# A change to a kernel

A Trainium2 kernel in raw Bass for eight cores. Each change is traced through the code before it is run; then its result is given, and at the end why.

## The inputs

From the reference program:

~~~python
kernel_name = 'mk_flamingo_gated_d1_seqx_r2_fdb9d1'
~~~

The reference program's inputs, by name, type and shape, before any split over the cores:

~~~text
x: float32 [2, 1024, 2048]
ctx_4096: float32 [2, 2048, 2048]
g_xattn: float32 [1]
g_ffn: float32 [1]
L0_xattn_x1_scale: float32 [1]
L0_xattn_x1_zp: float32 [1]
L0_xattn_x2_scale: float32 [1]
L0_xattn_x2_zp: float32 [1]
L0_ffn_qweight: int32 [8, 2048, 64]
L0_ffn_lut4: float32 [2048, 16]
L0_ffn_lut8: float32 [2048, 256]
L0_ffn_bias: float32 [2048]
~~~

## The kernel

This version passes the check below. Parts that the changes do not touch are left out, as marked.

~~~python
import numpy as np
import concourse.bass as bass
from concourse import mybir
from contextlib import ExitStack
F32 = mybir.dt.float32
F16 = mybir.dt.float16
I32 = mybir.dt.int32
I16 = mybir.dt.int16
U8 = mybir.dt.uint8
ALU = mybir.AluOpType
ACT = mybir.ActivationFunctionType
AX = mybir.AxisListType
P = 128
CORES, B, S, D = 8, 2, 1024, 2048
TOK = 512
COLS = 1024
NT = TOK // P
KT = D // P
NC = 512
CH = D // NC
KP = 4
PIECES = KT // KP
OT = COLS // P
UNITS = 2 * OT
UI = D // 2
HALVES = 2 * NT
ROWS = 4
BANKS = 4
FILL = 4
WORDS = D // 32
LEVELS = 16
LEAVES = LEVELS // 2
SELECTS = LEAVES - 1
LAST = UNITS - 1
BATCHES = OT // 2
EPS = 1e-5
MID = 128.0
BIT0_AFTER = (1, 5, 9)
PAIRS = ((0, 1), (2, 3))
ORDER = ([(0, t) for t in range(NT)] + [(1, t) for t in range(NT)] + [(c, t) for pair in PAIRS for c in (2, 3) for t in pair])
POOL_ROWS = (1, 3, 5, 7)
ROWS_AFTER = {(5, 7): (1,), (6, 3): (3,), (7, 2): (5,), (7, 4): (7,)}
Y_BANKS = 2
AHEAD = 3
PAIRED = 4
TOP = 1024.0
TOP_WORD = float(np.array([0x64006400], np.int32).view(np.float32)[0])
QUAD = 32
FILL_AFTER = {8: 7, 10: 8, 13: 9, 16: 10, 19: 11, 22: 12, 24: 13, 26: 14, 28: 15}
SUBTRACT_AFTER = {half + 1: m for half, m in FILL_AFTER.items() if m != UNITS - 1}
X1_AFTER = {0: (0, 1), 2: (2, 3), 4: (4, 5), 5: (6, 7)}
X1_OUT_AFTER = {5: (0, 1), 6: (2, 3), 7: (4, 5), 8: (6, 7)}
EARLY = 12
Y_AFTER = {6: 0, 7: 1, 9: 2, 10: 3, 12: 4, 13: 5}
NSCALE = 1024.0
BITS = 0x01010101
LEAF_ORDER = ((0, 0), (1, 1), (3, 2), (2, 3), (5, 4), (7, 5), (6, 6), (4, 7))
def act_leaves(n):
    return (0, 3) if n >= 8 else (0,) if n == 0 else ()
def pool_leaves(n):
    return [i for i, _ in LEAF_ORDER if i not in act_leaves(n)]
def act_made(n, i):
    return sum(len(act_leaves(m)) for m in range(n)) + act_leaves(n)[::-1].index(i) + 1
def pool_made(n, i):
    return sum(len(pool_leaves(m)) for m in range(n)) + pool_leaves(n).index(i) + 1
class Count:
    def __init__(self):
        self.n = 0
    def tick(self):
        self.n += 1
        return self.n
def build(nc, x, ctx, par6, qplanes, lut4, bias, out):
    es = ExitStack()
    with es:
        def sb(name, shape, dt):
            return es.enter_context(nc.sbuf_tensor(name, shape, dt))
        def pb(name, shape, dt):
            return es.enter_context(nc.psum_tensor(name, shape, dt))
        def sem(name):
            return es.enter_context(nc.semaphore(name))
        x_v = x.rearrange("(t p) d -> t p d", p=P)
        ctx_v = ctx.rearrange("(k p) n -> p k n", p=P)
        q_v = qplanes.rearrange("(t p) b w -> p t (b w)", p=P)
        xs = sb("xs", [P, NT, D], F32)
# ... lines 85 to 95 left out
        q1T = q1_area[:, :].bitcast(F16).rearrange("p (t k m) -> p t k m", t=NT, k=KT)
# ... lines 97 to 114 left out
        ones = sb("ones", [P, NC], F16)
        c1m = sb("c1m", [P, 2, P], F16)
        cz = sb("cz", [P, NC], F16)
        r_hl = sb("r_hl", [P, NC], F16)
        st1 = sb("st1", [P, NT, 4, 6], F32)
        sums = sb("sums", [P, NT, CH], F32)
        squares = sb("squares", [P, NT], F32)
        unread = sb("unread", [P, D], U8)
        shift = sb("shift", [P, NT], F32)
        mean2 = sb("mean2", [P, NT], F32)
        ln = sb("ln", [P, 4, NT], F32)
        NEG_VAR, ROOT, HALF, GAIN = range(4)
        off = sb("off", [P, NT], F32)
        INV, ERR, RSTD, MEAN_R, SQ_EPS, SUM = range(6)
# ... lines 129 to 135 left out
        acc = pb("acc", [P, 4, NC], F32)
        acc_half = acc[:, :, :].bitcast(F16)
        tp = pb("tp", [P, 2, NC], F32)
        mk = pb("mk", [P, 1024], I32)
        mk_words = mk[:, 0:768].rearrange("p (b s w) -> p b s w", b=3, s=4)
        mk_bytes = mk[:, 0:768].bitcast(U8).rearrange("p (b n) -> p b n", b=3)
        bit_of = mk[:, 768:776]
        lnp = mk[:, 784:784 + 6 * NT].bitcast(F32).rearrange("p (a t) -> p a t", a=6)
        mv1 = mk[:, 816:816 + 2 * NT].bitcast(F32).rearrange("p (t m) -> p t m", m=2)
        par_in, lut_in, bias_in = sem("par_in"), sem("lut_in"), sem("bias_in")
        qw_in = [sem(f"qw_in{g}") for g in range(2)]
        x_in = [sem(f"x_in{t}") for t in range(NT)]
        ctx_in = [sem(f"ctx_in{j}") for j in range(PIECES)]
        dve_done = sem("dve_done")
        bits_set = sem("bits_set")
# ... lines 151 to 153 left out
        var_ready, root_ready, ln_ready = sem("var_ready"), sem("root_ready"), sem("ln_ready")
        row_scaled = sem("row_scaled")
        top_ready, rows_topped, slots_topped = sem("top_ready"), sem("rows_topped"), sem("slots_topped")
        cz_ready, r_full, r_hi, r_rest, r_lo = sem("cz_ready"), sem("r_full"), sem("r_hi"), sem("r_rest"), sem("r_lo")
        q1_full, q1_out = sem("q1_full"), sem("q1_out")
# ... lines 159 to 162 left out
        a_done, x1_added, x1_squared = sem("a_done"), sem("x1_added"), sem("x1_squared")
        shift_ready = sem("shift_ready")
# ... lines 165 to 169 left out
        def select_parts(n):
            return (slice(0, UI // 2), slice(UI // 2, UI)) if n == LAST else (slice(0, UI),)
        def w_blocks(n, v, e):
            k = 8 * (n % 2)
            return wT(n // 2)[:, k + v.start:k + v.stop, e]
        def w_banks(v):
            return tp[:, :, :].rearrange("p v (k m) -> p (v k) m", m=P)[:, v]
        def first_leaf(n):
            return leaf[:, 0] if n % AHEAD == 0 else leaf0[:, n % AHEAD - 1]
        def wT(o):
            return wT_lower[:, o] if o < OT // 2 else wT_upper[:, o - OT // 2]
        def nth(c, t):
            return ORDER.index((c, t)) + 1
        def bank(c, t):
            return acc[:, t] if c < 2 else acc[:, 2 * (c - 2) + t % 2]
        def q1_bank(n):
            return acc_half[:, n if n < BANKS else 2 + n % 2]
        def n_banks(n):
            pair = tp[:, :, :] if n % 2 else acc[:, 2 * (n // ROWS):2 * (n // ROWS) + 2]
            return pair.rearrange("p v (s m) -> p (v s) m", m=P)
        def row_slot(n):
            return rown[:, n % 2 if n < ROWS else n % ROWS]
        def n_part(n, e, s=slice(0, 8)):
            t, u = n // 2, n % 2
            return nT[:, :, e, t * P:(t + 1) * P].rearrange("p (s u) m -> p u s m", u=2)[:, u, s]
# ... lines 195 to 200 left out
        def _(sp):
            sp.dma_start(par[:, :], par6.partition_broadcast(P)).then_inc(par_in, 16)
            sp.dma_start(lut[:, :, :], lut4.rearrange("(t p) v -> p t v", p=P)).then_inc(lut_in, 16)
            def load_planes(g):
                sp.dma_start(qw[:, g % 2].rearrange("p t b w -> p t (b w)"), q_v[:, 2 * g:2 * g + 2]).then_inc(qw_in[g % 2], 16)
            def load_ctx(c, j):
                if c:
                    sp.wait_ge(ctx_scaled, PIECES * (c - 1) + j + 1)
                sp.dma_start(ctx_st[:, j], ctx_v[:, j * KP:(j + 1) * KP, c * NC:(c + 1) * NC]).then_inc(ctx_in[j], 16)
            load_planes(0)
            for t in range(NT):
                sp.dma_start(xs[:, t], x_v[t]).then_inc(x_in[t], 16)
                if t == 1:
                    load_ctx(0, 0)
            for j in range(1, PIECES):
                load_ctx(0, j)
            sp.dma_start(bia[:, :], bias.rearrange("(t p) -> p t", p=P), allow_slow_non_contiguous=True).then_inc(bias_in, 16)
            load_planes(1)
            for c in range(1, CH):
                for j in range(PIECES):
                    load_ctx(c, j)
            for g in range(2, BATCHES):
                sp.wait_ge(masks_made, 4 * (g - 1))
                sp.wait_ge(b0_ready, g - 1)
                load_planes(g)
            for o in range(OT):
                if o < len(Y_AFTER):
                    sp.wait_ge(y_ready, o + 1)
                else:
                    sp.wait_ge(y_last, o - len(Y_AFTER) + 1)
                sp.dma_start(out[o * P:(o + 1) * P, :], o_st[:, o % 2]).then_inc(out_done[o % 2], 16)
            for s in range(2):
                sp.wait_ge(out_done[s], 16 * (OT // 2))
        @block.gpsimd
        def _(pool):
            G = nc.gpsimd
# ... lines 237 to 248 left out
            def leaf_made(n, i):
                freed = dict(LEAF_ORDER)[i]
                if i == 0:
                    if n >= AHEAD:
                        pool.wait_ge(w_full, 2 * (n - AHEAD) + 2)
                elif n:
                    pool.wait_ge(selected, SELECTS * (n - 1) + freed)
                G.tensor_scalar(leaf[:, i] if i else first_leaf(n), b0_bytes(n), lutd[:, n // 2, i:i + 1],
                                lut[:, n // 2, 2 * i:2 * i + 1], ALU.mult, ALU.add).then_inc(pool_leaf_made, 1)
            def leaves(n):
                pool.wait_ge(b0_ready, n // 4 + 1)
                for a, i in enumerate(pool_leaves(n)):
                    leaf_made(n, i)
                    for m in ROWS_AFTER.get((n, a), ()):
                        n_rows(m)
            def n_rows(n):
                t, u = n // 2, n % 2
                pool.wait_ge(ln_ready, 3 + t // 2)
                if n < ROWS:
                    pool.wait_ge(a_done, nth(CH - 1, 1))
                    if n >= 2:
                        pool.wait_ge(n_full, n - 1)
                else:
                    pool.wait_ge(a_done, len(ORDER))
                    pool.wait_ge(n_full, ROWS)
                G.tensor_scalar(row_slot(n), xs[:, t, u * UI:(u + 1) * UI], lnx[:, 0, t:t + 1], lnx[:, 1, t:t + 1],
                                ALU.mult, ALU.add).then_inc(n_scaled[1], 1)
            def out_add(o):
                pool.wait_ge(y_scaled, o + 1)
                pool.wait_ge(x1_out, o + 1)
                G.tensor_tensor(o_st[:, o % 2], o_st[:, o % 2], x1T[:, o // 2, o % 2], ALU.add).then_inc(y_ready, 1)
            def zero_points():
                pool.wait_ge(der_ready, 1)
                pool.wait_ge(ones_ready, 1)
                G.tensor_scalar(c1m[:, 0], ones[:, 0:P], der[:, C1:C1 + 1], 0.0, ALU.mult, ALU.add).then_inc(cm_hi, 1)
                G.tensor_scalar(cz[:, :], ones[:, :], der[:, CZP:CZP + 1], 0.0, ALU.mult, ALU.add).then_inc(cz_ready, 1)
                pool.wait_ge(cm_hi, 1)
                G.tensor_scalar(c1m[:, 1], c1m[:, 0], -1.0, der[:, C1:C1 + 1], ALU.mult, ALU.add).then_inc(cm_ready, 1)
            pool.wait_ge(lut_ready, 1)
            leaves(0)
            zero_points()
# ... lines 290 to 295 left out
        def _(act):
            A = nc.scalar
            def root(n, t):
                act.wait_ge(var_ready, n if n < 3 else 2 * n - 2)
                A.activation(ln[:, ROOT, t], ln[:, NEG_VAR, t], ACT.Sqrt, scale=-1.0).then_inc(root_ready, 1)
            def leaves(n):
                if n >= UNITS:
                    return
                act.wait_ge(b0_ready, n // 4 + 1)
                for i in act_leaves(n)[::-1]:
                    if i == 0 and n >= AHEAD:
                        act.wait_ge(w_full, 2 * (n - AHEAD) + 2)
                    if i:
                        act.wait_ge(selected, SELECTS * (n - 1) + dict(LEAF_ORDER)[i])
                    A.activation(first_leaf(n) if i == 0 else leaf[:, i], b0_bytes(n), ACT.Identity,
                                 bias=lut[:, n // 2, 2 * i:2 * i + 1], scale=lutd[:, n // 2, i:i + 1]).then_inc(act_leaf_made, 1)
            def top_slot(s):
                act.wait_ge(top_ready, 1)
                A.activation(top_slots[:, s], top[:, 0:1].broadcast_to([P, 2048]), ACT.Copy).then_inc(slots_topped, 1)
            def scale(t):
                if t == 0:
                    act.wait_ge(rows_topped, 2)
                act.wait_ge(ln_ready, t // 2 + 1)
                A.activation(rowq_bytes[:, t, :, 0], xs[:, t], ACT.Relu, bias=lq[:, 1, t:t + 1],
                             scale=lq[:, 0, t:t + 1]).then_inc(row_scaled, 1)
            def q1_copy(n):
                t, h = n // 2, n % 2
                act.wait_ge(q1_full, n + 1)
                A.activation(q1T[:, t, 8 * h:8 * h + 8].rearrange("p k m -> p (k m)"), q1_bank(n), ACT.Copy,
                             bias=-(MID + TOP)).then_inc(q1_out, 1)
            def r_high():
                act.wait_ge(r_full, 1)
                A.activation(r_hl[:, :], tp[:, 0], ACT.Identity, bias=der[:, KC1:KC1 + 1]).then_inc(r_hi, 1)
            def r_low():
                act.wait_ge(r_rest, 1)
                low = slice(2 * QUAD, P)
                A.activation(r_hl[low, :], tp[low, 0], ACT.Identity, bias=der[low, KC1:KC1 + 1]).then_inc(r_lo, 1)
            def ctx_scale(c, j):
                act.wait_ge(ctx_in[j], 16 * (c + 1))
                if c == 0:
                    act.wait_ge(slots_topped, 2)
                if c == 1:
                    act.wait_ge(q1_full, HALVES)
                if c >= 2:
                    act.wait_ge(a_done, NT * (c - 1))
                A.activation(q2_bytes[:, c % 2, j * KP:(j + 1) * KP, :, 0], ctx_st[:, j], ACT.Relu, bias=par[:, Z2:Z2 + 1],
                             scale=der[:, RS2:RS2 + 1]).then_inc(ctx_scaled, 1)
            def x1_square(t):
                act.wait_ge(shift_ready, 2)
                act.wait_ge(x1_added, nth(CH - 1, t))
                if t:
                    act.wait_ge(x1_squared, t)
                A.activation(unread[:, :], xs[:, t], ACT.Square, bias=shift[:, t:t + 1], accum_out=squares[:, t:t + 1]).then_inc(x1_squared, 1)
            def w_high(n, v=slice(0, 8)):
                act.wait_ge(w_full, 2 * n + v.stop // 4)
                A.activation(w_blocks(n, v, 0), w_banks(v), ACT.Copy).then_inc(w_hi, (v.stop - v.start) // 4)
            def w_low(n, v=slice(0, 8)):
                act.wait_ge(w_rest, 2 * n + v.stop // 4)
                A.activation(w_blocks(n, v, 1), w_banks(v), ACT.Copy).then_inc(w_out, (v.stop - v.start) // 4)
# ... lines 355 to 367 left out
            def y_scale(o):
                act.wait_ge(f_done, o + 1)
                if o >= 2:
                    act.wait_ge(out_done[o % 2], 16 * (o // 2))
                A.activation(o_st[:, o % 2], acc[:, o % Y_BANKS], ACT.Copy, scale=ro[:, 0, o:o + 1]).then_inc(y_scaled, 1)
            def x1_copy(o):
                act.wait_ge(x1_full, o + 1)
                A.activation(x1T[:, o // 2, o % 2], acc[:, Y_BANKS + o % 2], ACT.Identity, bias=ro[:, 1, o:o + 1]).then_inc(x1_out, 1)
            def n_rows(n):
                t, u = n // 2, n % 2
                act.wait_ge(ln_ready, 3 + t // 2)
                if n < ROWS:
                    act.wait_ge(a_done, nth(CH - 1, 1))
                    if n >= 2:
                        act.wait_ge(n_full, n - 1)
                else:
                    act.wait_ge(a_done, len(ORDER))
                    act.wait_ge(n_full, ROWS)
                A.activation(row_slot(n), xs[:, t, u * UI:(u + 1) * UI], ACT.Identity, bias=lnx[:, 1, t:t + 1],
                             scale=lnx[:, 0, t:t + 1]).then_inc(n_scaled[0], 1)
            def n_high(n):
                act.wait_ge(n_full, n + 1)
                A.activation(n_part(n, 0), n_banks(n), ACT.Copy).then_inc(n_hi, 1)
            def n_low(n):
                act.wait_ge(n_rest, n + 1)
                A.activation(n_part(n, 1), n_banks(n), ACT.Copy).then_inc(n_lo, 1)
# ... lines 394 to 396 left out
            top_slot(1)
            act.wait_ge(lut_ready, 1)
            leaves(0)
            root(1, slice(0, 2))
            ctx_scale(0, 0)
            scale(0)
            scale(1)
            q1_copy(0)
            q1_copy(1)
            root(2, slice(2, 4))
            q1_copy(2)
            q1_copy(3)
            scale(2)
            ctx_scale(0, 1)
            scale(3)
            for n in range(4, HALVES):
                q1_copy(n)
            ctx_scale(0, 2)
            r_high()
            ctx_scale(0, 3)
            r_low()
            for j in range(PIECES):
                ctx_scale(1, j)
            ctx_scale(2, 0)
            w_high(0)
            ctx_scale(2, 1)
            w_low(0)
            ctx_scale(2, 2)
            ctx_scale(2, 3)
            ctx_scale(3, 0)
            w_high(1)
            ctx_scale(3, 1)
            w_low(1)
            ctx_scale(3, 2)
            ctx_scale(3, 3)
            x1_square(0)
            w_high(2)
            x1_square(1)
            w_low(2)
            root(3, slice(0, 2))
            w_high(3)
            n_rows(0)
            w_low(3)
            n_high(0)
            n_rows(2)
            n_high(1)
# ... lines 443 to 445 left out
            n_high(3)
            n_low(2)
            n_low(3)
            x1_square(2)
            x1_square(3)
            root(4, slice(2, 4))
            w_high(4)
            n_rows(4)
            w_low(4)
            n_rows(6)
            n_high(4)
            n_high(5)
# ... lines 458 to 472 left out
        def _(dve):
            V = nc.vector
            own = Count()
            def after(v):
                dve.wait_ge(dve_done, v)
            def step(inst):
                inst.then_inc(dve_done, 1)
                return own.tick()
            def col(i):
                return der[:, i:i + 1]
# ... lines 483 to 520 left out
            def tanh_used():
                dve.wait_ge(tanh_ready, 1)
                after(step(V.tensor_scalar(col(TFN), col(TF), 1.0 / NSCALE, None, ALU.mult)))
                a = step(V.tensor_scalar(ro[:, 0], rmax[:, 3], col(TFN), None, ALU.mult))
                after(a)
                V.tensor_tensor(col(ALPHA), col(SS), col(TX), ALU.mult).then_inc(der_ready, 1)
            def bit0(g):
                dve.wait_ge(qw_in[g % 2], 16 * (g // 2 + 1))
                if g >= 2:
                    n = 4 * (g - 1) - 1
                    dve.wait_ge(pool_leaf_made, pool_made(n, pool_leaves(n)[-1]))
                    dve.wait_ge(act_leaf_made, sum(len(act_leaves(m)) for m in range(n + 1)))
                low = bit_of[:, 0:1].rearrange("p (t w) -> p t w", t=1).broadcast_to([P, 2, WORDS])
                for s in range(8):
                    i = V.scalar_tensor_tensor(b0[:, g % 2, :, s], qw[:, g % 2, :, 0], s, low, ALU.logical_shift_right, ALU.bitwise_and)
                    if s < 7:
                        step(i)
                    else:
                        i.then_inc(b0_ready, 1)
            def unit(n):
                o, h = n // 2, n % 2
                if n:
                    dve.wait_ge(selected, SELECTS * n)
                words = qw[:, (o // 2) % 2, o % 2:o % 2 + 1, 1:4].rearrange("p a b w -> p b a w").broadcast_to([P, 3, 4, WORDS])
                bits = bit_of[:, 4 * h:4 * h + 4].rearrange("p (a s c) -> p a s c", a=1, c=1).broadcast_to([P, 3, 4, WORDS])
                V.tensor_tensor(mk_words[:, :, :, :], words, bits, ALU.bitwise_and).then_inc(masks_made, 1)
                dve.wait_ge(masks_made, n + 1)
                yield
                L = [first_leaf(n), *(leaf[:, i] for i in range(1, LEAVES))]
                for v, part in enumerate(select_parts(n)):
                    yield from tree(n, L, part, SELECTS * (n + v))
            def tree(n, L, part, before):
# ... lines 553 to 576 left out
                yield
            def some(steps):
                for _ in range(steps):
                    next(selects)
            def units():
                for n in range(UNITS):
                    yield from unit(n)
                    if n in BIT0_AFTER:
                        bit0(1 + BIT0_AFTER.index(n))
            def x_stats(t):
                dve.wait_ge(x_in[t], 16)
                for j in range(4):
                    a = step(V.bn_stats(st1[:, t, j], xs[:, t, j * NC:(j + 1) * NC]))
                after(a)
                step(V.bn_aggr(mv1[:, t], st1[:, t].rearrange("p a n -> p (a n)")))
            def root_of(n, t, between=lambda: None):
                between()
                dve.wait_ge(root_ready, n)
                after(step(V.reciprocal(lnp[:, INV, t], ln[:, ROOT, t])))
                after(step(V.tensor_tensor(ln[:, HALF, t], ln[:, NEG_VAR, t], lnp[:, INV, t], ALU.mult)))
                after(step(V.tensor_tensor(lnp[:, ERR, t], ln[:, HALF, t], lnp[:, INV, t], ALU.mult)))
                after(step(V.tensor_scalar(ln[:, GAIN, t], lnp[:, ERR, t], 0.5, 1.5, ALU.mult, ALU.add)))
                after(step(V.tensor_tensor(lnp[:, RSTD, t], ln[:, GAIN, t], lnp[:, INV, t], ALU.mult)))
            def normal_q1(n, t, between=lambda: None):
                after(own.n)
                V.tensor_scalar(ln[:, NEG_VAR, t], mv1[:, t, 1], -1.0, -EPS, ALU.mult, ALU.add).then_inc(var_ready, 1)
                V.tensor_scalar(shift[:, t], mv1[:, t, 0], -1.0, None, ALU.mult).then_inc(shift_ready, 1)
                dve.wait_ge(shift_ready, n)
                root_of(n, t, between)
                step(V.tensor_scalar(lq[:, 0, t], lnp[:, RSTD, t], col(RS1), None, ALU.mult))
                after(step(V.tensor_tensor(lnp[:, MEAN_R, t], shift[:, t], lnp[:, RSTD, t], ALU.mult)))
                V.tensor_scalar(lq[:, 1, t], lnp[:, MEAN_R, t], col(RS1), par[:, Z1:Z1 + 1], ALU.mult, ALU.add).then_inc(ln_ready, 1)
            def x1_add(c, t):
                dve.wait_ge(a_done, nth(c, t))
                v = xs[:, t, c * NC:(c + 1) * NC]
                V.scalar_tensor_tensor(v, bank(c, t), col(ALPHA), v, ALU.mult, ALU.add,
                                       accum_out=sums[:, t, c:c + 1]).then_inc(x1_added, 1)
            def x1_chunk(c, tiles=range(NT)):
                for t in tiles:
                    x1_add(c, t)
            def mean_n(pair):
                t = slice(pair[0], pair[-1] + 1)
                dve.wait_ge(x1_added, nth(CH - 1, pair[-1]))
                after(step(V.tensor_reduce(lnp[:, SUM, t], sums[:, t, :], AX.X, ALU.add)))
                step(V.tensor_scalar(mean2[:, t], lnp[:, SUM, t], 1.0 / D, None, ALU.mult))
                step(V.scalar_tensor_tensor(off[:, t], lnp[:, SUM, t], 1.0 / D, shift[:, t], ALU.mult, ALU.add))
            def normal_n(n, pair, between):
                t = slice(pair[0], pair[-1] + 1)
                dve.wait_ge(x1_squared, pair[-1] + 1)
                after(step(V.tensor_scalar(lnp[:, SQ_EPS, t], squares[:, t], 1.0 / D, EPS, ALU.mult, ALU.add)))
                for m in pair:
                    V.scalar_tensor_tensor(ln[:, NEG_VAR, m:m + 1], off[:, m:m + 1], off[:, m:m + 1], lnp[:, SQ_EPS, m:m + 1],
                                           ALU.mult, ALU.subtract).then_inc(var_ready, 1)
                dve.wait_ge(var_ready, 2 * n - 2)
                root_of(n, t, between)
                step(V.tensor_scalar(lnx[:, 0, t], lnp[:, RSTD, t], NSCALE, None, ALU.mult))
                after(step(V.tensor_tensor(lnp[:, MEAN_R, t], mean2[:, t], lnp[:, RSTD, t], ALU.mult)))
                V.tensor_scalar(lnx[:, 1, t], lnp[:, MEAN_R, t], -NSCALE, None, ALU.mult).then_inc(ln_ready, 1)
            selects = units()
            bit0(0)
            tanh_used()
            x_stats(0)
            x_stats(1)
            normal_q1(1, slice(0, 2))
            some(2)
            x_stats(2)
            x_stats(3)
            normal_q1(2, slice(2, 4), lambda: some(1))
            some(5)
            some(8)
            some(2)
            x1_chunk(0)
            some(6)
            x1_chunk(1, PAIRS[0])
            dve.wait_ge(bias_in, 16)
            step(V.tensor_scalar(ro[:, 1], bia[:, :], col(TF), None, ALU.mult))
            some(5)
            x1_chunk(1, PAIRS[1])
            some(3)
            x1_chunk(2, PAIRS[0])
            some(4)
            x1_chunk(3, PAIRS[0])
            some(1)
            mean_n(PAIRS[0])
            some(2)
            normal_n(3, PAIRS[0], lambda: some(1))
            x1_chunk(2, PAIRS[1])
            some(5)
            x1_chunk(3, PAIRS[1])
            some(1)
            mean_n(PAIRS[1])
            some(2)
            normal_n(4, PAIRS[1], lambda: some(1))
            for _ in selects:
                pass
            for o in range(len(Y_AFTER), OT):
                dve.wait_ge(f_done, o + 1)
                dve.wait_ge(x1_out, o + 1)
                dve.wait_ge(out_done[o % 2], 16 * (o // 2))
                V.scalar_tensor_tensor(o_st[:, o % 2], acc[:, o % Y_BANKS], ro[:, 0, o:o + 1], x1T[:, o // 2, o % 2],
                                       ALU.mult, ALU.add).then_inc(y_last, 1)
        @block.tensor
        def _(pe):
            T = nc.tensor
            def q1_fill(n):
                pe.wait_ge(row_scaled, n // 2 + 1)
                if n >= BANKS:
                    pe.wait_ge(q1_out, 3 if n == 4 else 4 if n == 5 else n - 1)
                for k in range(KT // 2):
                    last = T.transpose(q1_bank(n)[:, k * P:(k + 1) * P], rowq[:, n, k * P:(k + 1) * P], ident[:, :])
                last.then_inc(q1_full, 1)
            def row_sums():
                pe.wait_ge(q1_out, HALVES)
                for k in range(KT):
                    last = T.matmul(tp[:, 0], ones[:, 0:P], q1T[:, :, k], start=k == 0, stop=k == KT - 1)
                last.then_inc(r_full, 1)
            def r_subtract():
                pe.wait_ge(r_hi, 1)
                T.matmul(tp[:, 0], negative[:, :], r_hl[:, :], start=False, stop=True, skip_group_check=True).then_inc(r_rest, 1)
            def w_fill(n, halves=range(2)):
                for v in halves:
                    pe.wait_ge(selected, SELECTS * (n + 1 + (v if n == LAST else 0)))
                    if n == 0:
                        pe.wait_ge(r_lo, 1)
                    elif n == PAIRED:
                        pe.wait_ge(n_lo, 4)
                    elif n == PAIRED + 1:
                        pe.wait_ge(n_lo, 8)
                    if n:
                        pe.wait_ge(w_out, 2 * (n - 1) + v + 1)
                    for k in range(4):
                        last = T.matmul(tp[:, v, k * P:(k + 1) * P], first_leaf(n)[:, (4 * v + k) * P:(4 * v + k + 1) * P],
                                        ident32[:, :], start=k == 0, stop=True, is_transpose=True, skip_group_check=True)
                    last.then_inc(w_full, 1)
            def w_subtract(n, halves=range(2)):
                for v in halves:
                    pe.wait_ge(w_hi, 2 * n + (v + 1 if n == LAST else 2))
                    T.matmul(tp[:, v].rearrange("p (k m) -> p k m", m=P), negative[:, :], w_blocks(n, slice(4 * v, 4 * v + 4), 0),
                             start=False, stop=True, skip_group_check=True).then_inc(w_rest, 1)
            def n_fill(n):
                by = n in POOL_ROWS
                pe.wait_ge(n_scaled[by], sum((m in POOL_ROWS) == by for m in range(n + 1)))
                if n == 1:
                    pe.wait_ge(w_out, 2 * PAIRED)
                elif n == 5:
                    pe.wait_ge(w_out, 2 * PAIRED + 2)
                elif n % ROWS == 0:
                    pe.wait_ge(x1_added, nth(2 + n // ROWS, 3))
                else:
                    pe.wait_ge(n_lo, n - 1)
                rows = row_slot(n).rearrange("p (t s) -> p s t", s=8)
                for i in range(2 * FILL):
                    last = T.matmul(n_banks(n)[:, i], rows[:, i], ident32[:, :], start=i % FILL == 0, stop=True,
                                    is_transpose=True, skip_group_check=True)
                last.then_inc(n_full, 1)
            def n_subtract(n):
                pe.wait_ge(n_hi, n + 1)
                for v in range(2):
                    part = slice(FILL * v, FILL * v + FILL)
                    last = T.matmul(n_banks(n)[:, part], negative[:, :], n_part(n, 0, part), start=False, stop=True, skip_group_check=True)
                last.then_inc(n_rest, 1)
            def x1_fill(o):
                side = acc[:, Y_BANKS + o % 2]
                if o >= 2:
                    pe.wait_ge(x1_out, o - 1)
                for t in range(NT):
                    last = T.transpose(side[:, t * P:(t + 1) * P], xs[:, t, o * P:(o + 1) * P], ident32[:, :])
                last.then_inc(x1_full, 1)
            def off_middle(c, tiles):
                for t in tiles:
                    for e in range(2):
                        for k in range(KT):
                            T.matmul(bank(c, t), c1m[:, e], q2[:, c % 2, k], start=False, stop=False)
            def x1_piece(c, j, tiles):
                pe.wait_ge(ctx_scaled, PIECES * c + j + 1)
                if j == 0:
                    if c == 0:
                        pe.wait_ge(q1_out, 4 if tiles[0] == 0 else HALVES)
                    elif c == 1:
                        pe.wait_ge(x1_added, nth(0, tiles[-1]))
                    elif tiles[0] == 0:
                        pe.wait_ge(x1_added, nth(1, 1 + 2 * (c - 2)))
                    else:
                        pe.wait_ge(x1_added, nth(c, 1))
                if j == PIECES - 1:
                    if c == 0 and tiles[0] == 0:
                        pe.wait_ge(cm_ready, 1)
                        pe.wait_ge(cz_ready, 1)
                        pe.wait_ge(r_lo, 1)
                    with pe.If(off_mid > 0):
                        off_middle(c, tiles)
                    pe.end_ifs()
                for t in tiles:
                    if j == PIECES - 1:
                        T.matmul(bank(c, t), r_hl[:, t * P:(t + 1) * P], cz[:, :], start=False, stop=False)
                    for k in range(j * KP, (j + 1) * KP):
                        last = T.matmul(bank(c, t), q1T[:, t, k], q2[:, c % 2, k], start=k == 0, stop=k == KT - 1)
                    if j == PIECES - 1:
                        last.then_inc(a_done, 1)
            def ffn_pair(n, pair):
                o, h = n // 2, n % 2
                m = slice(pair[0] * P, (pair[-1] + 1) * P)
                pe.wait_ge(n_lo, 4 if pair[0] == 0 else 8)
                pe.wait_ge(w_out, 2 * n + 2)
                for k in range(8 * h, 8 * h + 8):
# ... lines 782 to 785 left out
                if h == 1 and pair[0]:
                    last.then_inc(f_done, 1)
            def ffn(n):
                o, h = n // 2, n % 2
# ... lines 790 to 792 left out
                for v in range(2):
# ... lines 794 to 803 left out
                    if h == 1 and v == 1:
                        last.then_inc(f_done, 1)
                    if n == LAST and v == 0:
                        w_subtract(LAST, (1,))
# ... lines 808 to 813 left out
            pe.wait_ge(flag_ready, 1)
            off_mid = pe.value_load(flag[0:1, 0:1], min_val=0, max_val=1)
            p0, p1 = PAIRS
            for n in range(4):
                q1_fill(n)
            x1_piece(0, 0, p0)
            for n in range(4, HALVES):
                q1_fill(n)
            x1_piece(0, 1, p0)
            x1_piece(0, 0, p1)
            x1_piece(0, 1, p1)
            row_sums()
            x1_piece(0, 2, p0)
            x1_piece(0, 2, p1)
            r_subtract()
# ... lines 829 to 835 left out
            w_subtract(0)
            x1_piece(1, 2, p1)
            x1_piece(1, 3, p1)
            x1_piece(2, 0, p0)
            x1_piece(2, 1, p0)
            w_fill(1)
            x1_piece(2, 2, p0)
            x1_piece(2, 3, p0)
            x1_piece(3, 0, p0)
            w_subtract(1)
            x1_piece(3, 1, p0)
            x1_piece(3, 2, p0)
            x1_piece(3, 3, p0)
            x1_piece(2, 0, p1)
            w_fill(2)
            x1_piece(2, 1, p1)
            x1_piece(2, 2, p1)
            w_subtract(2)
            x1_piece(2, 3, p1)
            x1_piece(3, 0, p1)
            w_fill(3)
            x1_piece(3, 1, p1)
            w_subtract(3)
            x1_piece(3, 2, p1)
            n_fill(0)
            x1_piece(3, 3, p1)
            n_fill(1)
            n_subtract(0)
            n_fill(2)
            n_subtract(1)
            n_fill(3)
            n_subtract(2)
# ... lines 868 to 887 left out
                    w_subtract(5 + n // 2)
                for o in X1_AFTER.get(n, ()):
                    x1_fill(o)
            for n in range(PAIRED, UNITS):
                ffn(n)
                for o in X1_AFTER.get(n, ()):
                    x1_fill(o)
def declare_and_build(nc):
    def given(name, shape, dt=F32):
        return nc.dram_tensor(name, shape, dt, kind="ExternalInput").ap()
    x = given("x", (TOK, D))
    ctx = given("ctx", (D, D))
    par6 = given("par6", (6,))
    planes = given("planes", (COLS, 4, WORDS), I32)
    lut4 = given("lut4", (COLS, LEVELS))
    bias = given("bias", (COLS,))
    out = nc.dram_tensor("out", (COLS, TOK), F32, kind="ExternalOutput").ap()
    build(nc, x, ctx, par6, planes, lut4, bias, out)
# ... lines 906 to 912 left out
    lut4, bias = np.asarray(L0_ffn_lut4), np.asarray(L0_ffn_bias)
# ... lines 914 to 918 left out
        def own_first(a, axis):
            return np.roll(a, -h * (a.shape[axis] // 2), axis)
# ... lines 921 to 935 left out
~~~

## The check

Each version is built for the chip and then run in the instruction-level simulator with its race detector on. The run must end, and the outputs must be finite and agree with the reference within bounds. A version can fail by a data race, a semaphore race, a deadlock, NaN or inf, wrong values, a read of memory that it has not written, or a refusal by the build. The simulator fills memory that was never written with NaN and refuses most reads of bytes that still belong to an earlier tile.

## Change 1, to the kernel above

~~~diff
--- before.py
+++ after.py
@@ -37,6 +37,7 @@
 MID = 128.0
 BIT0_AFTER = (1, 5, 9)
 PAIRS = ((0, 1), (2, 3))
+Q1_BANKS = (2, 3, 4, 5, 2, 5, 3, 5)
 ORDER = ([(0, t) for t in range(NT)] + [(1, t) for t in range(NT)] + [(c, t) for pair in PAIRS for c in (2, 3) for t in pair])
 POOL_ROWS = (1, 3, 5, 7)
 ROWS_AFTER = {(5, 7): (1,), (6, 3): (3,), (7, 2): (5,), (7, 4): (7,)}
@@ -46,8 +47,9 @@
 TOP = 1024.0
 TOP_WORD = float(np.array([0x64006400], np.int32).view(np.float32)[0])
 QUAD = 32
-FILL_AFTER = {8: 7, 10: 8, 13: 9, 16: 10, 19: 11, 22: 12, 24: 13, 26: 14, 28: 15}
+FILL_AFTER = {9: 8, 12: 9, 15: 10, 18: 11, 20: 12, 23: 13, 25: 14, 28: 15}
 SUBTRACT_AFTER = {half + 1: m for half, m in FILL_AFTER.items() if m != UNITS - 1}
+SQUARES = tuple((t, part) for pair in PAIRS for part in range(2) for t in pair)
 X1_AFTER = {0: (0, 1), 2: (2, 3), 4: (4, 5), 5: (6, 7)}
 X1_OUT_AFTER = {5: (0, 1), 6: (2, 3), 7: (4, 5), 8: (6, 7)}
 EARLY = 12
@@ -56,7 +58,7 @@
 BITS = 0x01010101
 LEAF_ORDER = ((0, 0), (1, 1), (3, 2), (2, 3), (5, 4), (7, 5), (6, 6), (4, 7))
 def act_leaves(n):
-    return (0, 3) if n >= 8 else (0,) if n == 0 else ()
+    return (0, 3) if n >= 9 else (0,) if n == 0 else ()
 def pool_leaves(n):
     return [i for i, _ in LEAF_ORDER if i not in act_leaves(n)]
 def act_made(n, i):
@@ -118,7 +120,8 @@
         r_hl = sb("r_hl", [P, NC], F16)
         st1 = sb("st1", [P, NT, 4, 6], F32)
         sums = sb("sums", [P, NT, CH], F32)
-        squares = sb("squares", [P, NT], F32)
+        squares = sb("squares", [P, 2, NT], F32)
+        square_rest = sb("square_rest", [P, NT], F32)
         unread = sb("unread", [P, D], U8)
         shift = sb("shift", [P, NT], F32)
         mean2 = sb("mean2", [P, NT], F32)
@@ -136,6 +139,7 @@
         acc = pb("acc", [P, 4, NC], F32)
         acc_half = acc[:, :, :].bitcast(F16)
         tp = pb("tp", [P, 2, NC], F32)
+        tp_half = tp[:, :, :].bitcast(F16)
         mk = pb("mk", [P, 1024], I32)
         mk_words = mk[:, 0:768].rearrange("p (b s w) -> p b s w", b=3, s=4)
         mk_bytes = mk[:, 0:768].bitcast(U8).rearrange("p (b n) -> p b n", b=3)
@@ -144,7 +148,7 @@
         mv1 = mk[:, 816:816 + 2 * NT].bitcast(F32).rearrange("p (t m) -> p t m", m=2)
         par_in, lut_in, bias_in = sem("par_in"), sem("lut_in"), sem("bias_in")
         qw_in = [sem(f"qw_in{g}") for g in range(2)]
-        x_in = [sem(f"x_in{t}") for t in range(NT)]
+        x_in = [[sem(f"x_in{t}_{h}") for h in range(2)] for t in range(NT)]
         ctx_in = [sem(f"ctx_in{j}") for j in range(PIECES)]
         dve_done = sem("dve_done")
         bits_set = sem("bits_set")
@@ -183,7 +187,8 @@
         def bank(c, t):
             return acc[:, t] if c < 2 else acc[:, 2 * (c - 2) + t % 2]
         def q1_bank(n):
-            return acc_half[:, n if n < BANKS else 2 + n % 2]
+            v = Q1_BANKS[n]
+            return acc_half[:, v] if v < BANKS else tp_half[:, v - BANKS]
         def n_banks(n):
             pair = tp[:, :, :] if n % 2 else acc[:, 2 * (n // ROWS):2 * (n // ROWS) + 2]
             return pair.rearrange("p v (s m) -> p (v s) m", m=P)
@@ -209,7 +214,9 @@
                 sp.dma_start(ctx_st[:, j], ctx_v[:, j * KP:(j + 1) * KP, c * NC:(c + 1) * NC]).then_inc(ctx_in[j], 16)
             load_planes(0)
             for t in range(NT):
-                sp.dma_start(xs[:, t], x_v[t]).then_inc(x_in[t], 16)
+                for h in range(2):
+                    half = slice(h * UI, (h + 1) * UI)
+                    sp.dma_start(xs[:, t, half], x_v[t][:, half]).then_inc(x_in[t][h], 16)
                 if t == 1:
                     load_ctx(0, 0)
             for j in range(1, PIECES):
@@ -263,7 +270,7 @@
                         n_rows(m)
             def n_rows(n):
                 t, u = n // 2, n % 2
-                pool.wait_ge(ln_ready, 3 + t // 2)
+                pool.wait_ge(ln_ready, 4 + t // 2)
                 if n < ROWS:
                     pool.wait_ge(a_done, nth(CH - 1, 1))
                     if n >= 2:
@@ -296,7 +303,7 @@
         def _(act):
             A = nc.scalar
             def root(n, t):
-                act.wait_ge(var_ready, n if n < 3 else 2 * n - 2)
+                act.wait_ge(var_ready, n if n < 4 else 2 * n - 3)
                 A.activation(ln[:, ROOT, t], ln[:, NEG_VAR, t], ACT.Sqrt, scale=-1.0).then_inc(root_ready, 1)
             def leaves(n):
                 if n >= UNITS:
@@ -315,7 +322,7 @@
             def scale(t):
                 if t == 0:
                     act.wait_ge(rows_topped, 2)
-                act.wait_ge(ln_ready, t // 2 + 1)
+                act.wait_ge(ln_ready, min(t, 2) + 1)
                 A.activation(rowq_bytes[:, t, :, 0], xs[:, t], ACT.Relu, bias=lq[:, 1, t:t + 1],
                              scale=lq[:, 0, t:t + 1]).then_inc(row_scaled, 1)
             def q1_copy(n):
@@ -324,7 +331,7 @@
                 A.activation(q1T[:, t, 8 * h:8 * h + 8].rearrange("p k m -> p (k m)"), q1_bank(n), ACT.Copy,
                              bias=-(MID + TOP)).then_inc(q1_out, 1)
             def r_high():
-                act.wait_ge(r_full, 1)
+                act.wait_ge(r_full, 2)
                 A.activation(r_hl[:, :], tp[:, 0], ACT.Identity, bias=der[:, KC1:KC1 + 1]).then_inc(r_hi, 1)
             def r_low():
                 act.wait_ge(r_rest, 1)
@@ -340,12 +347,14 @@
                     act.wait_ge(a_done, NT * (c - 1))
                 A.activation(q2_bytes[:, c % 2, j * KP:(j + 1) * KP, :, 0], ctx_st[:, j], ACT.Relu, bias=par[:, Z2:Z2 + 1],
                              scale=der[:, RS2:RS2 + 1]).then_inc(ctx_scaled, 1)
-            def x1_square(t):
-                act.wait_ge(shift_ready, 2)
-                act.wait_ge(x1_added, nth(CH - 1, t))
-                if t:
-                    act.wait_ge(x1_squared, t)
-                A.activation(unread[:, :], xs[:, t], ACT.Square, bias=shift[:, t:t + 1], accum_out=squares[:, t:t + 1]).then_inc(x1_squared, 1)
+            def x1_square(t, part):
+                act.wait_ge(shift_ready, 3)
+                act.wait_ge(x1_added, nth(CH - 1 if part else CH - 2, t))
+                v = slice((CH - 1) * NC, D) if part else slice(0, (CH - 1) * NC)
+                if t or part:
+                    act.wait_ge(x1_squared, SQUARES.index((t, part)))
+                A.activation(unread[:, v], xs[:, t, v], ACT.Square, bias=shift[:, t:t + 1],
+                             accum_out=squares[:, part, t:t + 1]).then_inc(x1_squared, 1)
             def w_high(n, v=slice(0, 8)):
                 act.wait_ge(w_full, 2 * n + v.stop // 4)
                 A.activation(w_blocks(n, v, 0), w_banks(v), ACT.Copy).then_inc(w_hi, (v.stop - v.start) // 4)
@@ -375,7 +384,7 @@
                 A.activation(x1T[:, o // 2, o % 2], acc[:, Y_BANKS + o % 2], ACT.Identity, bias=ro[:, 1, o:o + 1]).then_inc(x1_out, 1)
             def n_rows(n):
                 t, u = n // 2, n % 2
-                act.wait_ge(ln_ready, 3 + t // 2)
+                act.wait_ge(ln_ready, 4 + t // 2)
                 if n < ROWS:
                     act.wait_ge(a_done, nth(CH - 1, 1))
                     if n >= 2:
@@ -397,20 +406,23 @@
             top_slot(1)
             act.wait_ge(lut_ready, 1)
             leaves(0)
-            root(1, slice(0, 2))
-            ctx_scale(0, 0)
+            root(1, slice(0, 1))
             scale(0)
-            scale(1)
+            root(2, slice(1, 2))
             q1_copy(0)
             q1_copy(1)
-            root(2, slice(2, 4))
+            ctx_scale(0, 0)
+            scale(1)
             q1_copy(2)
             q1_copy(3)
+            root(3, slice(2, 4))
             scale(2)
             ctx_scale(0, 1)
+            q1_copy(4)
+            q1_copy(5)
             scale(3)
-            for n in range(4, HALVES):
-                q1_copy(n)
+            q1_copy(6)
+            q1_copy(7)
             ctx_scale(0, 2)
             r_high()
             ctx_scale(0, 3)
@@ -418,25 +430,27 @@
             for j in range(PIECES):
                 ctx_scale(1, j)
             ctx_scale(2, 0)
+            ctx_scale(2, 1)
             w_high(0)
-            ctx_scale(2, 1)
+            ctx_scale(2, 2)
             w_low(0)
-            ctx_scale(2, 2)
             ctx_scale(2, 3)
+            w_high(1)
             ctx_scale(3, 0)
-            w_high(1)
+            w_low(1)
             ctx_scale(3, 1)
-            w_low(1)
+            x1_square(0, 0)
+            x1_square(1, 0)
             ctx_scale(3, 2)
+            w_high(2)
             ctx_scale(3, 3)
-            x1_square(0)
-            w_high(2)
-            x1_square(1)
             w_low(2)
-            root(3, slice(0, 2))
+            x1_square(0, 1)
+            x1_square(1, 1)
             w_high(3)
+            w_low(3)
+            root(4, slice(0, 2))
             n_rows(0)
-            w_low(3)
             n_high(0)
             n_rows(2)
             n_high(1)
@@ -446,12 +460,14 @@
             n_high(3)
             n_low(2)
             n_low(3)
-            x1_square(2)
-            x1_square(3)
-            root(4, slice(2, 4))
+            x1_square(2, 0)
+            x1_square(3, 0)
+            x1_square(2, 1)
+            x1_square(3, 1)
             w_high(4)
+            root(5, slice(2, 4))
+            w_low(4)
             n_rows(4)
-            w_low(4)
             n_rows(6)
             n_high(4)
             n_high(5)
@@ -583,12 +599,13 @@
                     yield from unit(n)
                     if n in BIT0_AFTER:
                         bit0(1 + BIT0_AFTER.index(n))
-            def x_stats(t):
-                dve.wait_ge(x_in[t], 16)
-                for j in range(4):
+            def x_stats(t, h):
+                dve.wait_ge(x_in[t][h], 16)
+                for j in range(2 * h, 2 * h + 2):
                     a = step(V.bn_stats(st1[:, t, j], xs[:, t, j * NC:(j + 1) * NC]))
-                after(a)
-                step(V.bn_aggr(mv1[:, t], st1[:, t].rearrange("p a n -> p (a n)")))
+                if h == 1:
+                    after(a)
+                    step(V.bn_aggr(mv1[:, t], st1[:, t].rearrange("p a n -> p (a n)")))
             def root_of(n, t, between=lambda: None):
                 between()
                 dve.wait_ge(root_ready, n)
@@ -620,14 +637,16 @@
                 after(step(V.tensor_reduce(lnp[:, SUM, t], sums[:, t, :], AX.X, ALU.add)))
                 step(V.tensor_scalar(mean2[:, t], lnp[:, SUM, t], 1.0 / D, None, ALU.mult))
                 step(V.scalar_tensor_tensor(off[:, t], lnp[:, SUM, t], 1.0 / D, shift[:, t], ALU.mult, ALU.add))
+                dve.wait_ge(x1_squared, SQUARES.index((pair[-1], 0)) + 1)
+                step(V.tensor_scalar(square_rest[:, t], squares[:, 0, t], 1.0 / D, EPS, ALU.mult, ALU.add))
             def normal_n(n, pair, between):
                 t = slice(pair[0], pair[-1] + 1)
-                dve.wait_ge(x1_squared, pair[-1] + 1)
-                after(step(V.tensor_scalar(lnp[:, SQ_EPS, t], squares[:, t], 1.0 / D, EPS, ALU.mult, ALU.add)))
+                dve.wait_ge(x1_squared, SQUARES.index((pair[-1], 1)) + 1)
+                after(step(V.scalar_tensor_tensor(lnp[:, SQ_EPS, t], squares[:, 1, t], 1.0 / D, square_rest[:, t], ALU.mult, ALU.add)))
                 for m in pair:
                     V.scalar_tensor_tensor(ln[:, NEG_VAR, m:m + 1], off[:, m:m + 1], off[:, m:m + 1], lnp[:, SQ_EPS, m:m + 1],
                                            ALU.mult, ALU.subtract).then_inc(var_ready, 1)
-                dve.wait_ge(var_ready, 2 * n - 2)
+                dve.wait_ge(var_ready, 2 * n - 3)
                 root_of(n, t, between)
                 step(V.tensor_scalar(lnx[:, 0, t], lnp[:, RSTD, t], NSCALE, None, ALU.mult))
                 after(step(V.tensor_tensor(lnp[:, MEAN_R, t], mean2[:, t], lnp[:, RSTD, t], ALU.mult)))
@@ -635,38 +654,39 @@
             selects = units()
             bit0(0)
             tanh_used()
-            x_stats(0)
-            x_stats(1)
-            normal_q1(1, slice(0, 2))
-            some(2)
-            x_stats(2)
-            x_stats(3)
-            normal_q1(2, slice(2, 4), lambda: some(1))
-            some(5)
-            some(8)
-            some(2)
+            x_stats(0, 0)
+            x_stats(0, 1)
+            normal_q1(1, slice(0, 1))
+            x_stats(1, 0)
+            x_stats(1, 1)
+            normal_q1(2, slice(1, 2))
+            x_stats(2, 0)
+            some(1)
+            x_stats(2, 1)
+            x_stats(3, 0)
+            x_stats(3, 1)
+            normal_q1(3, slice(2, 4))
+            some(15)
             x1_chunk(0)
             some(6)
             x1_chunk(1, PAIRS[0])
             dve.wait_ge(bias_in, 16)
             step(V.tensor_scalar(ro[:, 1], bia[:, :], col(TF), None, ALU.mult))
-            some(5)
+            some(3)
             x1_chunk(1, PAIRS[1])
-            some(3)
+            some(6)
             x1_chunk(2, PAIRS[0])
-            some(4)
+            some(8)
             x1_chunk(3, PAIRS[0])
+            mean_n(PAIRS[0])
             some(1)
-            mean_n(PAIRS[0])
-            some(2)
-            normal_n(3, PAIRS[0], lambda: some(1))
+            normal_n(4, PAIRS[0], lambda: some(1))
             x1_chunk(2, PAIRS[1])
             some(5)
             x1_chunk(3, PAIRS[1])
+            mean_n(PAIRS[1])
             some(1)
-            mean_n(PAIRS[1])
-            some(2)
-            normal_n(4, PAIRS[1], lambda: some(1))
+            normal_n(5, PAIRS[1], lambda: some(1))
             for _ in selects:
                 pass
             for o in range(len(Y_AFTER), OT):
@@ -680,15 +700,17 @@
             T = nc.tensor
             def q1_fill(n):
                 pe.wait_ge(row_scaled, n // 2 + 1)
-                if n >= BANKS:
-                    pe.wait_ge(q1_out, 3 if n == 4 else 4 if n == 5 else n - 1)
+                if n >= 4:
+                    pe.wait_ge(q1_out, n - 1 - Q1_BANKS[n - 1::-1].index(Q1_BANKS[n]) + 1)
                 for k in range(KT // 2):
                     last = T.transpose(q1_bank(n)[:, k * P:(k + 1) * P], rowq[:, n, k * P:(k + 1) * P], ident[:, :])
                 last.then_inc(q1_full, 1)
-            def row_sums():
-                pe.wait_ge(q1_out, HALVES)
+            def row_sums(pair):
+                pe.wait_ge(q1_out, 2 * pair[-1] + 2)
+                m = slice(pair[0] * P, (pair[-1] + 1) * P)
                 for k in range(KT):
-                    last = T.matmul(tp[:, 0], ones[:, 0:P], q1T[:, :, k], start=k == 0, stop=k == KT - 1)
+                    last = T.matmul(tp[:, 0, m], ones[:, 0:P], q1T[:, pair[0]:pair[-1] + 1, k], start=k == 0 and pair[0] == 0,
+                                    stop=k == KT - 1, skip_group_check=True)
                 last.then_inc(r_full, 1)
             def r_subtract():
                 pe.wait_ge(r_hi, 1)
@@ -750,13 +772,11 @@
             def x1_piece(c, j, tiles):
                 pe.wait_ge(ctx_scaled, PIECES * c + j + 1)
                 if j == 0:
-                    if c == 0:
-                        pe.wait_ge(q1_out, 4 if tiles[0] == 0 else HALVES)
-                    elif c == 1:
+                    if c == 1:
                         pe.wait_ge(x1_added, nth(0, tiles[-1]))
-                    elif tiles[0] == 0:
+                    elif c and tiles[0] == 0:
                         pe.wait_ge(x1_added, nth(1, 1 + 2 * (c - 2)))
-                    else:
+                    elif c:
                         pe.wait_ge(x1_added, nth(c, 1))
                 if j == PIECES - 1:
                     if c == 0 and tiles[0] == 0:
@@ -767,6 +787,8 @@
                         off_middle(c, tiles)
                     pe.end_ifs()
                 for t in tiles:
+                    if c == 0:
+                        pe.wait_ge(q1_out, 2 * t + j // 2 + 1)
                     if j == PIECES - 1:
                         T.matmul(bank(c, t), r_hl[:, t * P:(t + 1) * P], cz[:, :], start=False, stop=False)
                     for k in range(j * KP, (j + 1) * KP):
@@ -814,15 +836,23 @@
             pe.wait_ge(flag_ready, 1)
             off_mid = pe.value_load(flag[0:1, 0:1], min_val=0, max_val=1)
             p0, p1 = PAIRS
-            for n in range(4):
-                q1_fill(n)
-            x1_piece(0, 0, p0)
-            for n in range(4, HALVES):
-                q1_fill(n)
+            q1_fill(0)
+            q1_fill(1)
+            x1_piece(0, 0, (0,))
+            q1_fill(2)
+            q1_fill(3)
+            x1_piece(0, 0, (1,))
+            row_sums(p0)
+            q1_fill(4)
+            q1_fill(5)
             x1_piece(0, 1, p0)
-            x1_piece(0, 0, p1)
-            x1_piece(0, 1, p1)
-            row_sums()
+            x1_piece(0, 0, (2,))
+            x1_piece(0, 1, (2,))
+            q1_fill(6)
+            q1_fill(7)
+            x1_piece(0, 0, (3,))
+            x1_piece(0, 1, (3,))
+            row_sums(p1)
             x1_piece(0, 2, p0)
             x1_piece(0, 2, p1)
             r_subtract()
@@ -836,31 +866,31 @@
             w_subtract(0)
             x1_piece(1, 2, p1)
             x1_piece(1, 3, p1)
+            w_fill(1)
             x1_piece(2, 0, p0)
             x1_piece(2, 1, p0)
-            w_fill(1)
+            w_subtract(1)
             x1_piece(2, 2, p0)
             x1_piece(2, 3, p0)
             x1_piece(3, 0, p0)
-            w_subtract(1)
             x1_piece(3, 1, p0)
+            w_fill(2)
+            x1_piece(2, 0, p1)
+            x1_piece(2, 1, p1)
+            w_subtract(2)
             x1_piece(3, 2, p0)
             x1_piece(3, 3, p0)
-            x1_piece(2, 0, p1)
-            w_fill(2)
-            x1_piece(2, 1, p1)
+            w_fill(3)
             x1_piece(2, 2, p1)
-            w_subtract(2)
             x1_piece(2, 3, p1)
+            w_subtract(3)
             x1_piece(3, 0, p1)
-            w_fill(3)
             x1_piece(3, 1, p1)
-            w_subtract(3)
+            n_fill(0)
             x1_piece(3, 2, p1)
-            n_fill(0)
-            x1_piece(3, 3, p1)
             n_fill(1)
             n_subtract(0)
+            x1_piece(3, 3, p1)
             n_fill(2)
             n_subtract(1)
             n_fill(3)
@@ -888,8 +918,11 @@
                     w_subtract(5 + n // 2)
                 for o in X1_AFTER.get(n, ()):
                     x1_fill(o)
+            w_fill(7)
             for n in range(PAIRED, UNITS):
                 ffn(n)
+                if n == PAIRED:
+                    w_subtract(7)
                 for o in X1_AFTER.get(n, ()):
                     x1_fill(o)
 def declare_and_build(nc):
~~~

### Trace

1. Hunks in diff order.
- `Q1_BANKS`: q1 transposes go to acc banks 2, 3 and, through `tp_half`, tp banks 0, 1.
- `FILL_AFTER` loses unit 7 and shifts; `SQUARES` is new; `act_leaves` starts at 9.
- `squares` becomes [P,2,NT]; `square_rest` [P,NT] is new.
- `x_in` is split per half row; the x loads are halved.
- `ln_ready`, `var_ready`, `root_ready`, `shift_ready` thresholds grow by one group; `r_full` becomes 2.
- `x1_square(t, part)` works in two column parts; the ACT order is rewritten.
- DVE: `x_stats(t, h)`, three `normal_q1`, a new step in `mean_n`, a new operand in `normal_n`, new `some` counts.
- PE: `q1_fill` wait formula, `row_sums(pair)`, `x1_piece` waits, new order, `w_fill(7)` and `w_subtract(7)` moved.

2. Is a q1 bank refilled too soon? The banks are 2,3,4,5,2,5,3,5. For n=4 the reversed list (5,4,3,2) gives index 3, so the wait is 1 and copy 0 is done. For n=5 the index is 1, wait 4 (copy 3). For n=6 the index is 4, wait 2 (copy 1). For n=7 the index is 1, wait 6 (copy 5). Each is the last reader of its bank.

3. Do x1 pieces overwrite live q1 data? `x1_piece(0, 0, (2,))` writes acc 2 after `q1_out >= 5`, so copy 4 is finished. Tile 3 writes acc 3 after 7, so copy 6 is finished. Pieces j=0,1 read k 0..7 and wait for 2t+1; j=2,3 wait for 2t+2. The K range matches the half that was copied.

4. `row_sums`. p0 waits for 4, which covers copy 2 out of tp 0. Its first matmul has `start` and clears the whole bank's bits. p1 has `start=False` on columns 256..511, whose bits are then clear, so it overwrites; the Trainium skill's PSUM page gives this as a working idiom. Of the two tp banks, only tp 1 receives transposes in between. `r_high` waits for both increments, and `r_subtract` finds all bits set.

5. Counts. `var_ready` reaches 1,2,3, then 5 and 7; `2 * n - 3` gives 5 and 7 for n=4,5. `root_ready` reaches 1..5. `ln_ready` is 1,2,3 for q1; `min(t, 2) + 1` gives 1,2,3,3. `4 + t // 2` gives 4 and 5. `shift_ready` is 3 in the end. All agree.

6. `x_stats`: each half waits on its own load semaphore, and `after(a)` at h=1 covers all four `bn_stats`, since `a` is a total of all steps. `scale(t)` is ordered after both loads through `ln_ready`.

7. ACT/PE cycles early on. ACT: root 1, scale 0, root 2, copies 0,1, ctx(0,0), scale 1, copies 2,3, root 3. PE: fills 0,1, piece (needs ctx_scaled 1), fills 2,3, and so on. Each wait points backwards. `q1_fill(6)` needs scale 3, which follows copy 5, and fill 5 precedes it.

8. Later order. `w_fill(2)` needs w_out up to 4; ACT `w_low(1)` comes before `ctx_scale(3, 1)`. `w_subtract(2)` needs `w_high(2)`, behind squares (0,0),(1,0), which need x1_added 9,10; PE issued those pieces earlier. `w_fill(3)` needs `w_low(2)`, behind `ctx_scale(3, 3)`. `w_subtract(3)` needs squares (0,1),(1,1), x1_added 12, whose pieces are issued. `n_fill(1)` needs Pool row 1: a_done 12, ln_ready 4 and leaves(5), whose first leaf needs w_full 6, already issued. No cycle is visible. The ACT middle and the PE loop with `FILL_AFTER` are left out.

9. `act_leaves(8)` empty: Pool makes all eight leaves of unit 8, and ACT writes leaf 3 of unit 9 only after `selected` 58. The consumer's waits sit in `made`, left out, and no change to it appears.

10. `SQUARES` order is (0,0),(1,0),(0,1),(1,1),(2,0),(3,0),(2,1),(3,1), the same as the ACT calls. `mean_n` waits 2 or 6, `normal_n` waits 4 or 8. The slices of `squares` are written before they are read.

11. Who orders `square_rest`? It is written by the last line of `mean_n`: `step(V.tensor_scalar(square_rest[:, t], squares[:, 0, t], ...))`. `step` increments `dve_done`, but no `after` follows. It is read in `normal_n`: `after(step(V.scalar_tensor_tensor(lnp[:, SQ_EPS, t], squares[:, 1, t], 1.0 / D, square_rest[:, t], ...)))`. That `after` comes once the reader has been issued. The wait in front is only `dve.wait_ge(x1_squared, ... + 1)`.

12. Could x1_squared carry the order? For pair 0 it is 4, raised by ACT `x1_square(1, 1)`, which waits for `shift_ready` 3, `x1_added` 12 and `x1_squared` 3. All the DVE increments behind those precede `mean_n`'s new step. ACT work in front of it (`w_high(2)`, `ctx_scale(3, 3)`, `w_low(2)`) needs selected 21 and older a_done and x1_added values. Pair 1 is similar: the value 8 rests on x1_added 16.

13. Could `some(1)` between the two close it? It advances the select generator once. `LEAF_ORDER` and `SELECTS` = 7 suggest one mask step plus seven selects, so after 39 advances the next is unit 4's last select, and after 46 it is unit 5's sixth. Such a select needs the previous one, issued before `mean_n`. A wait for its own completion before returning would cover `square_rest`; a mask step does that, but an ordinary select has no visible need to. The `tree` lines are left out, so this stays the one open way.

14. Did the earlier form need a wait here? Formerly `normal_n`'s first operation read only `squares`, and its `after` then covered `off` and `mean2`. The new operand moved a dependence in front of that wait. The VectorE page of the Trainium skill says the pipeline drain does not make a same-engine read-after-write safe; a semaphore does. It also reports that one intervening operation hid the staleness on silicon, but that is a measured effect and no ordering edge. The kernel waits on its own engine even for the overwrite of `unread` and of the mask words.

15. Operand rules: [P,1] and [P,2] fp32 SBUF columns, all starting at partition 0, are legal for the new VectorE operations. The SBUF growth is tens of bytes per partition.

16. Weighing: banks, counts, accumulation bits and the visible queue order hold. The remaining fault is the read of `square_rest` in `normal_n`, which no printed wait orders after its write in `mean_n`, for both pairs and on every schedule. Values would probably be right, so the race detector is expected to speak first, at pair 0.

Verdict before the run: it fails with a data race (chance of passing: 13 in 100).

### Result

The version failed with a data race.

~~~text
RaceCondition: Single-core race (core 0)
READ(square_rest) without proper synchronization with prior op WRITE(square_rest) which is DVE instruction #153, but this READ is only synchronized with DVE instructions through #150.
Prior Instruction I-1012 : DVE TensorScalarPtr wait:S[x1_squared]>=2 out=[dt.float32@square_rest_set:[[4, 128], [1, 2]]] in=[dt.float32@squares_set:[[8, 128], [1, 2]], 0.00048828125, 0.00001] op0=AluOpType.mult reverse0=False op1=AluOpType.add reverse1=False apply_transpose=False is_tensor_scalar_addr=False is_scalar_tensor_tensor=False is_tensor_tensor_scan=False negate_second_output=False  update:S[dve_done]++1
Current Instruction I-1016 : DVE TensorScalarPtr wait:S[x1_squared]>=4 out=[dt.float32@mk_set+800:[[1024, 128], [1, 2]]] in=[dt.float32@squares_set+4:[[8, 128], [1, 2]], 0.00048828125, dt.float32@square_rest_set:[[4, 128], [1, 2]]] op0=AluOpType.mult reverse0=False op1=AluOpType.add reverse1=False apply_transpose=False is_tensor_scalar_addr=False is_scalar_tensor_tensor=True is_tensor_tensor_scan=False negate_second_output=False  update:S[dve_done]++1
~~~

## Trying a fix

Step 11 found it: DVE write #153 (I-1012, waiting for x1_squared 2) is the `square_rest` line of `mean_n`, and I-1016 in `normal_n` waits only for x1_squared 4. The reader needs every earlier `dve_done` tick first. A wait there covers both pairs.

~~~diff
--- before.py
+++ after.py
@@ -643,4 +643,5 @@
                 t = slice(pair[0], pair[-1] + 1)
                 dve.wait_ge(x1_squared, SQUARES.index((pair[-1], 1)) + 1)
+                after(own.n)
                 after(step(V.scalar_tensor_tensor(lnp[:, SQ_EPS, t], squares[:, 1, t], 1.0 / D, square_rest[:, t], ALU.mult, ALU.add)))
                 for m in pair:
~~~

`own.n` is the number of ticks already issued, so the wait covers the write of `square_rest`, asks for no later count and cannot deadlock. It adds no tick, so later targets stay. The risk lies behind the first fault: pair 1, leaf 3 of unit 8 moved to Pool, and the moved `w_fill(7)` have not been checked to the end, and parts of their queues are left out. The visible orders hold, so passing is likely. Chance of passing: 79 in 100.

The patched version deadlocked.

~~~text
DeadlockException: Deadlock detected!
simulate(): machine quiescent with 16 timeline(s) still parked — deadlock:
  Core 0: ACT waits for PE, PE waits for ACT.
  The program has branches, so an instruction said to be still to come may never run.
  Core 0: ACT is stuck at I-635 (Activation, kernel.py:384): x1_full (Sem150) is 4 and must be >= 5. PE I-2859 (Matmult, kernel.py:766) would add 1, but comes 14 instructions after I-2841, where PE is stuck; 3 more instructions would add to it.
  Core 0: PE is stuck at I-2841 (Matmult, kernel.py:731): w_out (Sem145) is 14 and must be >= 15. ACT I-641 (Activation, kernel.py:363) would add 2, but comes 4 instructions after I-635, where ACT is stuck; 9 more instructions would add to i
~~~

### A second try, on top of the first

The first fault is gone; the deadlock it hid now shows. PE stands in `w_fill(8)`: `2 * (n - 1) + v + 1` is 15 and w_out is 14, so `w_low(7)` is missing. Change 1 put this fill in half 9 through `9: 8`, likely inside `ffn(4)`. But `w_subtract(7)` and the `x1_fill(4)` of `X1_AFTER` come only after `ffn(4)`. ACT stands in `x1_copy(4)`, which needs x1_full 5, four instructions before `w_low(7)`. So moving `w_subtract(7)` alone is not enough: fill 8 must follow `x1_fill(4)` and `x1_fill(5)` too. Half 10, its place before the change, supplies both and keeps fill 7 early. The next fill, `12: 9`, already follows `w_subtract(8)` and the x1 fills 6 and 7 behind `ffn(5)`.

~~~diff
--- before.py
+++ after.py
@@ -48,5 +48,5 @@
 TOP_WORD = float(np.array([0x64006400], np.int32).view(np.float32)[0])
 QUAD = 32
-FILL_AFTER = {9: 8, 12: 9, 15: 10, 18: 11, 20: 12, 23: 13, 25: 14, 28: 15}
+FILL_AFTER = {10: 8, 12: 9, 15: 10, 18: 11, 20: 12, 23: 13, 25: 14, 28: 15}
 SUBTRACT_AFTER = {half + 1: m for half, m in FILL_AFTER.items() if m != UNITS - 1}
 SQUARES = tuple((t, part) for pair in PAIRS for part in range(2) for t in pair)
~~~

PE then runs `ffn(4)`, `w_subtract(7)`, x1 fills 4 and 5, and fill 8 in half 10, so ACT reaches `w_low(7)` first. `SUBTRACT_AFTER` moves unit 8 to half 11, before fill 9 in half 12 and well before `ffn(8)`. No total changes. The later fills at 15, 18, 20, 23 and 25 also follow their predecessors' subtracts. What remains is the left-out ACT and Pool order around the y steps, so passing is likely. Chance of passing: 84 in 100.

The patched version passed the check.

The run confirms both mends together: no race or deadlock was reported and the values passed; the patched version was not run on a chip. `after(own.n)` cures the race. The first try said that the reader needs every earlier tick; it needs only a wait that covers the write of `square_rest`, whose tick is the last one in the printed lines. `10: 8` cures the cycle, giving up fill 8 half a unit early. The first try's "The visible orders hold" was wrong. That fill 8 "must follow" `x1_fill(5)` rests on left-out ACT lines and was not marked so.

## Why change 1 failed

Program order on one Vector queue does not order a read after a write; a semaphore wait does. The message and the VectorE page of the Trainium skill carry the rule. In the kernel before change 1 the first operation of `normal_n` read only `squares`, and its own `after` covered `off` and `mean2` before they were read.

The second rule is that an in-order TensorE queue must not wait for a ScalarE step that needs TensorE work standing later in that queue. Fill 8 waited for `w_low(7)`, which needs `w_subtract(7)` and stands behind `x1_copy(4)`. Before change 1 fill 7 stood in half 8, its subtract in half 9 and fill 8 in half 10, after the x1 fills behind `ffn(4)`.

Chip harm of the race is unclear. The page measured stale reads between consecutive operations and none with one intervening operation, and a select likely stands between here. That is an observation, not a guarantee.

The trace in hindsight. The forecast of a data race was right, and steps 11 to 14 decided it. Step 15 is false in "fp32 SBUF columns": the output `lnp[:, SQ_EPS, t]` lies in PSUM, in `mk` at word 784 + 4*4 = 800. Step 13 rested on the left-out `tree` lines; the message closes its doubt for pair 0.

Step 16 is false where it says that the visible queue order holds, and step 8 let that order stand too easily. The entry `9: 8` and the place of `w_subtract(7)` were both printed, and the run of the first try showed the deadlock that they bring. Step 8 did say that its loop was unseen. The patched version passed with fill 8 back in half 10.

To carry over. When part of a computation is hoisted earlier on VectorE and its result becomes an input of a later first operation, check that a wait that covers the write, directly or through another engine, stands before that read and not only after it. When a fill is moved in an in-order queue, check that all that its wait needs from that queue is issued first.
